# A change to a kernel

A Trainium2 kernel in raw Bass. Each change is traced through the code before it is run; then its result is given, and at the end why.

## The inputs

The reference program's inputs, by name, type and shape:

~~~text
x: float32 [64, 128, 256]
adj: float32 [64, 128, 128]
L0_gnn_W_q: float32 [256, 256]
L0_gnn_b_q: float32 [256]
L0_gnn_W_k: float32 [256, 256]
L0_gnn_b_k: float32 [256]
L0_gnn_W_v: float32 [256, 256]
L0_gnn_b_v: float32 [256]
L0_gnn_w_g: float32 [512]
L0_gnn_b_g: float32 []
L1_gnn_Wq: float32 [256, 256]
L1_gnn_bq: float32 [256]
L1_gnn_Wk: float32 [256, 256]
L1_gnn_bk: float32 [256]
L1_gnn_Wc: float32 [256, 256]
L1_gnn_gamma: float32 [256]
L1_gnn_beta: float32 [256]
L2_gnn_fc_w: float32 [256, 256]
L2_gnn_fc_b: float32 [256]
L2_gnn_q_w: float32 [1, 256]
L2_gnn_q_b: float32 [1]
L2_gnn_k_w: float32 [1, 256]
L2_gnn_k_b: float32 [1]
L3_gnn_Wq: float32 [256, 256]
L3_gnn_bq: float32 [256]
L3_gnn_Wk: float32 [256, 256]
L3_gnn_bk: float32 [256]
L3_gnn_Wv: float32 [256, 256]
L3_gnn_bv: float32 [256]
L3_gnn_Wo: float32 [256, 256]
L3_gnn_bo: float32 [256]
L3_gnn_gamma: float32 [256]
L3_gnn_beta: float32 [256]
~~~

## The kernel

This version passes the check below. Parts that the changes do not touch are left out, as marked.

~~~python
# ... lines 1 to 3 stand in the diff
P = 128
D = 256
C = D // P
H = 8
R = 4
HD = D // H
G = 4
U = 2
BANK = 512
LN_EPS = 1e-5
LOG_EPS = 1e-9
ADJ_MIN = 1e-8
# ... lines 16 to 60 stand in the diff
               L3_Wq, L3_bq, L3_Wk, L3_bk, L3_Wv, L3_bv, L3_Wo, L3_bo, L3_gamma, L3_beta, out):
    fp32, fp32r = mybir.dt.float32, mybir.dt.float32r
    ALU, ACT, AX = mybir.AluOpType, mybir.ActivationFunctionType, mybir.AxisListType
    QUADS = x.shape[0] // G
# ... lines 65 to 67 left out
    with ctx:
        def sb(name, shape, dt=fp32):
            return ctx.enter_context(nc.sbuf_tensor(name, shape, dt))
        def sem(name):
# ... lines 72 to 103 stand in the diff
        b3o = sb("b3o", [P, D])
# ... lines 105 to 122 left out
        x_in = sb("x_in", [P, G, D])
# ... lines 124 to 136 stand in the diff
        far1, far2 = sb("far1", [P, G, P]), sb("far2", [P, G, P])
        x1r = sb("x1r", [P, G, D])
        tT = sb("tT", [P, C, G, P])
        y1 = sb("y1", [P, G, D + 1])
# ... lines 141 to 147 stand in the diff
        m2, s2, e2, p2, p2T = (sb(n, [P, G, P]) for n in ("m2", "s2", "e2", "p2", "p2T"))
        nm2, sum2, rs2 = sb("nm2", [P, G]), sb("sum2", [P, G]), sb("rs2", [P, G])
# ... lines 150 to 165 stand in the diff
                                            for k in ("lnv", "rsta", "rstb", "rstc", "rstd", "nmr"))
        eps_col = sb("eps_col", [P, 1])
        weights_in = sem("weights_in")
        ident_done = sem("ident_done")
        const_done = sem("const_done")
        setup_full = sem("setup_full")
# ... lines 172 to 188 stand in the diff
        rst_done = {n: sem(f"rst_done{n}") for n in "13"}
        norm_done = {n: sem(f"norm_done{n}") for n in "13"}
        zn_done = {n: sem(f"zn_done{n}") for n in "13"}
        chain = {n: sem(f"dve_chain{n}") for n in "ABC"}
        act_chain = {n: sem(f"act_chain{n}") for n in "13"}
        pool_chain = sem("pool_chain")
        passed = sem("passed")
        out_ready = sem("out_ready")
# ... lines 197 to 203 stand in the diff
            emit(first)
            emit(second)
# ... lines 206 to 220 stand in the diff
        @block.sync
# ... lines 222 to 235 stand in the diff
                    need(eng, cols_done, q)
                    eng.dma_start(x_in[:, :, :], quad(graphs, q)).then_inc(x_loaded, 16)
                    eng.dma_start(adjA[:, :, :], quad(edges, q)).then_inc(adjA_loaded, 16)
                if "B" in step.stations:
# ... lines 240 to 252 stand in the diff
            eng.wait_ge(pool_chain, 1)
            eng.affine_select(out=ident[:, :], in_=ident[:, :], compare_op=ALU.not_equal, fill=1.0,
                              base=0, pattern=[[-1, P]], channel_multiplier=1).then_inc(ident_done, 1)
            def work(step):
                if "B" in step.stations:
                    q = step.quad["B"]
                    eng.wait_ge(edge_done, q + 1)
                    eng.sem_inc(passed, 1)
                    eng.tensor_scalar(far1[:, :, :], edge[:, :, :], -1.0, MASKED1, ALU.add, ALU.mult)\
                       .then_inc(far_done, 1)
                    eng.wait_ge(adjB_loaded, 16 * (q + 1))
                    eng.sem_inc(passed, 1)
                    eng.tensor_scalar(far2[:, :, :], adjB[:, :, :], -1.0, MASKED2, ALU.add, ALU.mult)\
                       .then_inc(far_done, 1)
                if "C" in step.stations:
                    q = step.quad["C"]
                    eng.wait_ge(zn_done["3"], q + 1)
                    need(eng, stored, 16 * q)
                    eng.tensor_tensor(o3[:, :, :], zn3[:, :, :], g3[:, :].unsqueeze(1).broadcast_to([P, G, D]),
                                      ALU.mult).then_inc(pool_chain, 1)
# ... lines 273 to 294 stand in the diff
                for g in range(G):
                    act(e[:, g, :], s[:, g, :], ACT.Exp, bias=nm[:, g:g + 1],
                        accum_out=sums[:, g:g + 1]).then_inc(exp_, 1)
            def norm(step, st, k, z, zn):
# ... lines 299 to 306 left out
                for g in range(G):
                    last = act(zn[:, g, :], z[:, g, :], ACT.Identity, bias=nmr[k][:, g:g + 1],
                               scale=rstd[k][:, g:g + 1])
                last.then_inc(zn_done[k], 1)
            flat = lambda t, c: t[:, c].rearrange("p g i -> p (g i)")
            def work(step):
                for s in step.order:
                    c = int(s[-1]) if s[-1].isdigit() else 0
                    if s in ("a_xT0", "a_xT1"):
                        need(eng, x1_done, 4 * step.quad["A"])
                        take(step, s, lambda ps: act(flat(xT, c), ps, ACT.Copy))
                    elif s == "a_AT":
                        take(step, s, lambda ps: act(wT0[:, :, :].rearrange("p g i -> p (g i)"), ps, ACT.Identity,
                                                     bias=eps_col[:, 0:1]))
                    elif s in ("a_Q0", "a_Q1"):
# ... lines 322 to 328 stand in the diff
                        take(step, s, lambda ps: act(x1r[:, U * c:U * c + U, :].rearrange("p g d -> p (g d)"), ps,
                                                     ACT.Copy))
                    elif s in ("b_t0", "b_t1"):
# ... lines 332 to 339 stand in the diff
                        take(step, s, lambda ps: act(p1T[:, :, :].rearrange("p g i -> p (g i)"), ps, ACT.Copy))
                    elif s == "b_ln1":
                        norm(step, "B", "1", z1, zn1)
# ... lines 343 to 349 left out
                    elif s == "b_P2T":
                        take(step, s, lambda ps: act(p2T[:, :, :].rearrange("p g i -> p (g i)"), ps, ACT.Copy))
                    elif s in ("c_Q0", "c_Q1"):
# ... lines 353 to 362 stand in the diff
        @block.vector
# ... lines 364 to 374 stand in the diff
            eng.tensor_scalar_mul(b0q_scaled[:, :], b0q[:, :], SCALE)
            eng.tensor_scalar_mul(b3q_scaled[:, :], b3q[:, :], SCALE)
            for n, name in enumerate(SETUP):
# ... lines 378 to 391 left out
                elif name == "cqk2":
                    ins = eng.tensor_tensor(cqk2[:, :], ps[:, 0:2], qkb2[:, :], ALU.add)
                elif name == "b3o":
                    ins = eng.tensor_tensor(b3o[:, :], ps[:, 0:D], b3o[:, :], ALU.add)
                ins.then_inc(setup_out, 1)
            def work(step):
                links = {st: 0 for st in step.stations}
                def link(st, ins):
                    links[st] += 1
                    ins.then_inc(chain[st], 1)
                    eng.wait_ge(chain[st], LINKS[st] * step.quad[st] + links[st])
                def begin(job):
# ... lines 404 to 441 stand in the diff
                    for g in range(G):
                        ins = eng.bn_stats(stats[k][:, g, :], z[:, g, :])
                    link(st, ins)
                    eng.sem_inc(passed, 1)
# ... lines 446 to 459 left out
                for s in step.order:
# ... lines 461 to 466 left out
                    elif s == "a_cols":
                        b, n = step.turn("a_V3")
                        eng.wait_ge(taken[b], n)
                        eng.tensor_scalar(ac[:, :, 0], v0[:, :, D], b0g[:, 0:1], None, ALU.add)
# ... lines 471 to 491 stand in the diff
                        link("B", eng.tensor_scalar(rr1[:, :], y1[:, :, D], r1[:, 0:1], None, ALU.add))
                        eng.wait_ge(far_done, 2 * step.quad["B"] + 2)
                        b, n, ps = begin(s)
                        for g in range(G):
                            ins = eng.scalar_tensor_tensor(out=s1[:, g, :], in0=ps[:, g * P:(g + 1) * P],
# ... lines 497 to 501 left out
                    elif s == "b_soft1":
                        eng.wait_ge(exp1, G * (step.quad["B"] + 1))
                        link("B", eng.reciprocal(rs1[:, :], sum1[:, :]))
                        for g in range(G):
                            ins = eng.scalar_tensor_tensor(out=p1[:, g, :], in0=e1[:, g, :], scalar=rs1[:, g:g + 1],
                                                           in1=edge[:, g, :], op0=ALU.mult, op1=ALU.mult)
                        ins.then_inc(p1_done, 1)
                    elif s in ("b_ctx0", "b_ctx1"):
# ... lines 510 to 517 stand in the diff
                    elif s == "b_ln1":
                        for b, n in step.turns(("b_ctx0", "b_ctx1")):
                            eng.wait_ge(taken[b], n)
# ... lines 521 to 527 left out
                    elif s == "b_kb":
                        b, n, ps = begin(s)
                        eng.wait_ge(qk_done, step.quad["B"] + 1)
                        for g in range(G):
                            ins = eng.scalar_tensor_tensor(out=m2[:, g, :], in0=ps[:, g * P:(g + 1) * P],
# ... lines 533 to 536 left out
                        link("B", eng.scalar_tensor_tensor(out=s2[:, :, :], in0=m2[:, :, :], scalar=LEAK,
                                                           in1=m2[:, :, :], op0=ALU.mult, op1=ALU.max))
# ... lines 539 to 544 left out
                    elif s in ("b_o0", "b_o1"):
                        b, n, ps = begin(s)
                        eng.scalar_tensor_tensor(out=x3T[:, c].rearrange("p g i -> p (g i)"), in0=ps,
                                                 scalar=b2[:, c:c + 1],
                                                 in1=x2T[:, c].rearrange("p g i -> p (g i)"),
                                                 op0=ALU.add, op1=ALU.add).then_inc(taken[b], 1)
                    elif s == "c_AT":
# ... lines 552 to 568 stand in the diff
                    elif s == "c_ln3":
                        for b, n in step.turns(("c_O0", "c_O1")):
                            eng.wait_ge(taken[b], n)
# ... lines 572 to 575 left out
        def _(eng):
            mm = eng.matmul
# ... lines 578 to 580 left out
            for n, name in enumerate(SETUP):
# ... lines 582 to 585 left out
                for k in range(C):
                    part = slice(k * P, (k + 1) * P)
# ... lines 588 to 596 left out
                    elif name == "b3o":
                        last = mm(ps[:, 0:D], b3v[:, k:k + 1].broadcast_to([P, P]), W3oT[:, k, :], **two)
                if name in ("u1", "v1", "qk2"):
                    w, b, width = {"u1": (W1kT, b1q, 1), "v1": (W1qT, b1k, 1), "qk2": (W2, qk2, 2)}[name]
                    for c in range(C):
                        for k in range(C):
                            rhs = b[:, k, :] if width == 2 else b[:, k:k + 1]
                            last = mm(ps[:, c * width:(c + 1) * width], w[:, k, c * P:(c + 1) * P], rhs,
# ... lines 605 to 607 left out
            def work(step):
                def begin(job, *inputs):
                    b, n = step.turn(job)
                    need(eng, taken[b], n - 1)
                    for other, m in step.turns(inputs):
                        if other != b:
                            eng.wait_ge(taken[other], m)
                    return b, general[b]
                def ready(*jobs):
                    for b, n in step.turns(jobs):
                        eng.wait_ge(taken[b], n)
# ... lines 619 to 625 stand in the diff
                    for k in range(C):
                        last = mm(ps, w[:, k, c * P:(c + 1) * P], src[:, k].rearrange("p g i -> p (g i)"),
                                  start=k == 0, stop=k == C - 1)
                    last.then_inc(full[b], 1)
                def project(job, src, graphs, w, width, *inputs):
                    b, ps = begin(job, *inputs)
                    for n, g in enumerate(graphs):
                        for k in range(C):
# ... lines 634 to 694 stand in the diff
                    chunk = slice(c * P, (c + 1) * P)
# ... lines 696 to 704 left out
                    elif s[:3] == "a_V":
                        project(s, xT, [c], W0v, D + 2)
# ... lines 707 to 725 stand in the diff
                        turn_in(s, [x1T[:, k, U * c + g, :] for g in range(U) for k in range(C)])
                    elif s in ("b_t0", "b_t1"):
                        project_T(s, W1qk, c, x1T)
                    elif s[:3] == "b_y":
                        project(s, x1T, [c], W1c, D + 1)
                    elif s == "b_S":
                        b, ps = begin(s, "b_t0", "b_t1")
                        for g in range(G):
                            for k in range(C):
                                last = mm(ps[:, g * P:(g + 1) * P], tT[:, k, g, :], x1T[:, k, g, :],
# ... lines 736 to 740 left out
                    elif s in ("b_ctx0", "b_ctx1"):
                        b, ps = begin(s, "b_PT", f"b_y{U * c + 1}")
                        for g in range(U):
                            last = mm(ps[:, g * D:(g + 1) * D], p1T[:, U * c + g, :], y1[:, U * c + g, 0:D],
# ... lines 745 to 757 left out
                    elif s in ("b_o0", "b_o1"):
                        b, ps = begin(s, "b_P2T")
                        for g in range(G):
# ... lines 761 to 776 stand in the diff
        'L1_gnn_gamma', 'L1_gnn_beta', 'L2_gnn_fc_w', 'L2_gnn_fc_b', 'L2_gnn_q_w', 'L2_gnn_q_b',
        'L2_gnn_k_w', 'L2_gnn_k_b', 'L3_gnn_Wq', 'L3_gnn_bq', 'L3_gnn_Wk', 'L3_gnn_bk', 'L3_gnn_Wv',
        'L3_gnn_bv', 'L3_gnn_Wo', 'L3_gnn_bo', 'L3_gnn_gamma', 'L3_gnn_beta']
def kernel(**inputs):
# ... lines 781 to 791 left out
    shape = _np.asarray(inputs["x"]).shape
# ... lines 793 to 796 left out
~~~

## The check

Each version is built for the chip and then run in the instruction-level simulator with its race detector on. The run must end, and the outputs must be finite and agree with the reference within bounds. A version can fail by a data race, a semaphore race, a deadlock, NaN or inf, wrong values, a read of memory that it has not written, or a refusal by the build. The simulator fills memory that was never written with NaN and refuses most reads of bytes that still belong to an earlier tile.

## Change 1, to the kernel above

~~~diff
--- before.py
+++ after.py
@@ -1,3 +1,4 @@
+import re
 from contextlib import ExitStack
 import concourse.bass as bass
 from concourse import mybir
@@ -16,45 +17,68 @@
 MASKED1 = 1e18
 MASKED2 = 1e9
 LEAK = 0.01
-ORDER = [
-    "a_xT0", "a_xT1", "a_AT", "b_mask", "a_Q0", "a_K0", "a_Q1", "a_K1", "b_xr0", "b_xr1",
-    "a_V0", "a_V1", "a_V2", "a_V3", "a_cols", "b_t0", "b_t1", "a_rows0", "a_rows1",
-    "A0_scores", "b_y0", "b_y1", "b_y2", "b_y3", "A0_shift", "b_S",
-    "c_AT", "c_Q0", "c_K0", "c_Q1", "c_K1", "C0_scores", "b_soft1",
-    "c_V0", "c_V1", "C0_shift", "A0_out", "b_PT", "A1_scores", "b_ctx0", "b_ctx1", "b_ln1",
-    "c_xr0", "c_xr1", "A1_shift", "C0_out", "b_xT0", "b_xT1", "C1_scores",
-    "b_f0", "b_f1", "b_f2", "b_f3", "b_qk", "C1_shift", "A1_out", "b_kb", "b_soft2", "c_O0",
-    "C1_out", "b_P2T", "c_O1", "c_ln3", "b_o0", "b_o1",
-]
-NO_BANK = ("scores", "shift", "mask", "cols", "soft1", "soft2", "ln1", "ln3", "qk")
-def jobs_of(step):
-    if step.endswith("_out"):
-        return [step[:2] + "_av", step[:2] + "_sum"]
-    return [] if step.endswith(NO_BANK) else [step]
+TILES = G * C
+def tile_slots(station, work):
+    order = []
+    for n in range(TILES):
+        before, after = work.get(n, ((), ()))
+        order += [f"{station}_score{n}"]
+        if n % C == 0 and n:
+            order += [f"{station}_out{n // C - 1}"]
+        order += [*before, f"{station}_shift{n}", *after, f"{station}_turn{n}"]
+    return order
+ORDER = (
+    ["a_xT0", "a_xT1"]
+    + tile_slots("C", {
+        0: (["a_Q0"], ["b_xr0", "b_xr1"]),
+        1: (["b_t0"], ["b_t1"]),
+        2: (["b_y0"], ["b_S", "b_y1"]),
+        3: (["b_y2"], ["b_y3", "b_mask"]),
+        4: (["b_soft1", "b_PT"], ["a_K0"]),
+        5: (["b_ctx0"], ["b_ctx1", "b_ln1"]),
+        6: (["a_V0"], ["a_V1", "a_AT"]),
+        7: (["a_V2", "a_V3"], ["a_cols", "a_Q1"]),
+    })
+    + ["a_rows0", "a_rows1", "C_out3", "b_xT0", "b_xT1"]
+    + tile_slots("A", {
+        0: (["a_K1"], ["b_f0"]),
+        1: (["b_f1"], ["b_f2", "b_f3"]),
+        2: (["b_qk", "b_kb"], ["c_O0"]),
+        3: (["b_soft2", "b_P2T"], ["b_o0", "b_o1"]),
+        4: (["c_O1", "c_ln3"], ["c_Q0"]),
+        5: (["c_K0"], ["c_V0"]),
+        6: (["c_Q1"], ["c_AT"]),
+        7: (["c_K1"], ["c_V1"]),
+    })
+    + ["c_xr0", "c_xr1", "A_out3"]
+)
+NO_BANK = re.compile(r"[AC]_(score|shift|turn)|b_mask|a_cols|b_soft|b_ln|c_ln|b_qk")
+BANKS = 4
+STATION = {"c_Q": "B", "c_K": "B", "c_V": "B", "c_A": "B", "c_x": "B"}
 class Step:
     def __init__(self, stations, t, before):
         self.stations = stations
-        self.order = [s for s in ORDER if s[0].upper() in stations]
+        self.order = [s for s in ORDER if STATION.get(s[:3], s[0].upper()) in stations]
         self.quad = {"A": t, "B": t - 1, "C": t - 2}
-        jobs = [j for s in self.order for j in jobs_of(s)]
-        self.units = [s[:2] for s in self.order if s.endswith("_scores")]
-        self.place = {j: (n % 2, n // 2 + 1) for n, j in enumerate(jobs)}
-        self.banks = ((len(jobs) + 1) // 2, len(jobs) // 2)
+        jobs = [s for s in self.order if not NO_BANK.match(s)]
+        self.tiled = [s[0] for s in self.order if s.endswith("_score0")]
+        self.place = {j: (n % BANKS, n // BANKS + 1) for n, j in enumerate(jobs)}
+        self.jobs = [len(range(b, len(jobs), BANKS)) for b in range(BANKS)]
         self.before = before
     def after(self, steps=1):
-        return (self.before[0] + steps * self.banks[0], self.before[1] + steps * self.banks[1],
-                self.before[2] + steps * len(self.units))
+        jobs, tiles = self.before
+        return ([n + steps * m for n, m in zip(jobs, self.jobs)], tiles + steps * TILES * len(self.tiled))
     def turn(self, job):
         bank, n = self.place[job]
-        return bank, self.before[bank] + n
+        return bank, self.before[0][bank] + n
     def turns(self, jobs):
         last = {}
         for job in jobs:
             bank, n = self.place[job]
             last[bank] = max(n, last.get(bank, 0))
-        return [(bank, self.before[bank] + n) for bank, n in last.items()]
-    def unit(self, u):
-        return self.before[2] + self.units.index(u)
+        return [(bank, self.before[0][bank] + n) for bank, n in last.items()]
+    def tile(self, station, n):
+        return self.before[1] + TILES * self.tiled.index(station) + n
 def gnn_kernel(nc, x, adj, L0_W_q, L0_b_q, L0_W_k, L0_b_k, L0_W_v, L0_b_v, L0_w_g, L0_b_g,
                L1_Wq, L1_bq, L1_Wk, L1_bk, L1_Wc, L1_gamma, L1_beta,
                L2_fc_w, L2_fc_b, L2_q_w, L2_q_b, L2_k_w, L2_k_b,
@@ -72,32 +96,33 @@
             return ctx.enter_context(nc.semaphore(name))
         psum = ctx.enter_context(nc.psum_tensor("psum", [P, 8 * BANK], fp32))
         bank = lambda n: psum[:, n * BANK:(n + 1) * BANK]
-        scores = [bank(r).rearrange("p (g c j) -> p g c j", g=U, c=C) for r in range(R)]
-        turned = [bank(4 + b).rearrange("p (r i) -> p r i", r=R) for b in range(2)]
-        general = [bank(6), bank(7)]
+        scores = [bank(n).rearrange("p (r j) -> p r j", r=R) for n in range(2)]
+        turned = [bank(2 + n).rearrange("p (r i) -> p r i", r=R) for n in range(2)]
+        general = [bank(4 + n) for n in range(BANKS)]
         ident = sb("ident", [P, P])
         ident_r = sb("ident_r", [P, P], fp32r)
         ones = sb("ones", [P, HD])
         as_rows = lambda w: w.rearrange("(c p) n -> p c n", p=P)
         as_cols = lambda b: b.rearrange("(c p) -> p c", p=P)
         spread = lambda b: b.rearrange("(a n) -> a n", a=1).broadcast_to([P, b.shape[0]])
+        z1, zn1, z3, zn3, o3 = (sb(n, [P, G, D]) for n in ("z1", "zn1", "z3", "zn3", "o3"))
+        raw = lambda t, n: t[:, C * n:C * (n + 1), :]
         W0q, W0k = sb("W0q", [P, C, D]), sb("W0k", [P, C, D])
         W0v = sb("W0v", [P, C, D + 2])
         b0q, b0k, b0v, b0g = sb("b0q", [P, C]), sb("b0k", [P, C]), sb("b0v", [P, C]), sb("b0g", [P, 1])
         b0q_scaled = sb("b0q_scaled", [P, C])
-        W1q, W1k = sb("W1q", [P, C, D]), sb("W1k", [P, C, D])
-        W1qT, W1kT = sb("W1qT", [P, C, D]), sb("W1kT", [P, C, D])
+        W1q, W1k, W1qT, W1kT = raw(z3, 0), raw(z3, 1), raw(zn1, 0), raw(zn1, 1)
         W1qk = sb("W1qk", [P, C, D])
         W1c = sb("W1c", [P, C, D + 1])
         b1q, b1k = sb("b1q", [P, C]), sb("b1k", [P, C])
         u1 = sb("u1", [P, C])
         r1 = sb("r1", [P, 1])
         g1, be1 = sb("g1", [P, C]), sb("be1", [P, C])
-        W2 = sb("W2", [P, C, D])
+        W2 = raw(zn3, 0)
         W2T = sb("W2T", [P, C, D + 2])
         b2, qk2 = sb("b2", [P, C]), sb("qk2", [P, C, 2])
         qkb2, cqk2 = sb("qkb2", [P, 2]), sb("cqk2", [P, 2])
-        W3q, W3k, W3v, W3o = (sb(f"W3{n}", [P, C, D]) for n in "qkvo")
+        W3q, W3k, W3v, W3o = raw(zn3, 1), raw(o3, 0), raw(o3, 1), raw(z1, 0)
         W3qT, W3kT, W3vT, W3oT = (sb(f"W3{n}T", [P, C, D]) for n in "qkvo")
         b3q, b3k, b3v = sb("b3q", [P, C]), sb("b3k", [P, C]), sb("b3v", [P, C])
         b3q_scaled = sb("b3q_scaled", [P, C])
@@ -124,13 +149,14 @@
         adjA = sb("adjA", [P, G, P])
         xT = sb("xT", [P, C, G, P])
         wT0 = sb("wT0", [P, G, P])
-        qT0, kT0 = sb("qT0", [P, C, G, P]), sb("kT0", [P, C, G, P])
+        qT0 = sb("qT0", [P, C, G, P])
+        kD0 = sb("kD0", [P, C, G, R, P])
         v0 = sb("v0", [P, G, D + 2])
         ac = sb("ac", [P, G, 2])
         ac_hi = sb("ac_hi", [P, G, 2], fp32r)
         ac_lo = sb("ac_lo", [P, G, 2])
-        cols = [sb("cols_i", [P, G, R, HD]), sb("cols_j", [P, G, R, HD])]
-        rows = [sb("rows_i", [P, G, P], fp32r), sb("rows_j", [P, G, P], fp32r)]
+        cols = [sb("cols_i", [P, G, 4]), sb("cols_j", [P, G, 4])]
+        rows = [sb("rows_i", [4, G, P], fp32r), sb("rows_j", [4, G, P], fp32r)]
         x1T = sb("x1T", [P, C, G, P])
         adjB = sb("adjB", [P, G, P])
         edge = sb("edge", [P, G, P])
@@ -141,7 +167,6 @@
         rr1 = sb("rr1", [P, G])
         s1, e1, p1, p1T = (sb(n, [P, G, P]) for n in ("s1", "e1", "p1", "p1T"))
         nm1, sum1, rs1 = sb("nm1", [P, G]), sb("sum1", [P, G]), sb("rs1", [P, G])
-        z1, zn1 = sb("z1", [P, G, D]), sb("zn1", [P, G, D])
         x2T = sb("x2T", [P, C, G, P])
         f2 = sb("f2", [P, G, D + 2])
         qk = sb("qk", [P, G, 2])
@@ -150,16 +175,15 @@
         x3T = sb("x3T", [P, C, G, P])
         adjC = sb("adjC", [P, G, P])
         wT3 = sb("wT3", [P, G, P])
-        qT3, kT3 = sb("qT3", [P, C, G, P]), sb("kT3", [P, C, G, P])
+        qT3, kD3 = sb("qT3", [P, C, G, P]), sb("kD3", [P, C, G, R, P])
         v3 = sb("v3", [P, G, D])
         x3r = sb("x3r", [P, G, D])
         oT = sb("oT", [P, C, G, P])
-        z3, zn3, o3 = sb("z3", [P, G, D]), sb("zn3", [P, G, D]), sb("o3", [P, G, D])
-        negmax = sb("negmax", [P, R, U * C], fp32r)
-        expS = [sb(f"expS{n}", [P, R, U, C, P]) for n in range(2)]
-        pT = sb("pT", [P, R, U * C, P])
-        rinv = sb("rinv", [P, BANK])
-        onorm = sb("onorm", [P, U, C, P])
+        negmax = sb("negmax", [P, 2, R], fp32r)
+        expS = sb("expS", [P, 2, R, P])
+        pT = sb("pT", [P, R, 2 * C, P])
+        rinv = sb("rinv", [P, C, P])
+        onorm = sb("onorm", [P, C, P])
         stats = {n: sb(f"stats{n}", [P, G, 6]) for n in "13"}
         mv = {n: sb(f"mv{n}", [P, G, 2]) for n in "13"}
         lnv, rst0, rst1, rst2, rstd, nmr = ({n: sb(f"{k}{n}", [P, G]) for n in "13"}
@@ -172,17 +196,20 @@
         setup_out = sem("setup_out")
         x_loaded, adjA_loaded, adjB_loaded, adjC_loaded = (sem(n) for n in ("x_in_s", "adjA_s", "adjB_s", "adjC_s"))
         stored = sem("stored")
-        full = [sem("full0"), sem("full1")]
-        taken = [sem("taken0"), sem("taken1")]
+        full = [sem(f"full{b}") for b in range(BANKS)]
+        taken = [sem(f"taken{b}") for b in range(BANKS)]
         scored = sem("scored")
         negmaxed = sem("negmaxed")
         shifted = sem("shifted")
         exped = sem("exped")
-        t_full = [sem("t_full0"), sem("t_full1")]
-        t_taken = [sem("t_taken0"), sem("t_taken1")]
+        t_full = sem("t_full")
+        t_taken = sem("t_taken")
         cols_done = sem("cols_done")
         x1_done = sem("x1_done")
         edge_done, far_done = sem("edge_done"), sem("far_done")
+        x3r_done = sem("x3r_done")
+        proj3_done = sem("proj3_done")
+        wT3_done = sem("wT3_done")
         negmax1, exp1, p1_done = sem("negmax1"), sem("exp1"), sem("p1_done")
         negmax2, exp2, p2_done, qk_done = sem("negmax2"), sem("exp2"), sem("p2_done"), sem("qk_done")
         var_done = {n: sem(f"var_done{n}") for n in "13"}
@@ -197,7 +224,7 @@
         def need(eng, s, v):
             if not (isinstance(v, int) and v <= 0):
                 eng.wait_ge(s, v)
-        first = Step("A", 0, (0, 0, 0))
+        first = Step("A", 0, ([0] * BANKS, 0))
         second = Step("AB", 1, first.after())
         STEADY = QUADS - 2
         def steps(eng, emit):
@@ -206,15 +233,15 @@
             base = second.after()
             probe = Step("ABC", 2, base)
             with eng.Fori(0, STEADY) as n:
-                before = tuple(b + n * (a - b) for b, a in zip(base, probe.after()))
-                emit(Step("ABC", n + 2, before))
+                jobs = [b + n * m for b, m in zip(base[0], probe.jobs)]
+                emit(Step("ABC", n + 2, (jobs, base[1] + n * TILES * len(probe.tiled))))
             late = Step("BC", QUADS, probe.after(STEADY))
             emit(late)
             emit(Step("C", QUADS + 1, late.after()))
         SETUP = ["W1qT0", "W1qT1", "W1kT0", "W1kT1", "W2T0", "W2T1", "W3qT0", "W3qT1", "W3kT0", "W3kT1",
                  "W3vT0", "W3vT1", "W3oT0", "W3oT1", "W1qk0", "W1qk1", "u1", "v1", "r1", "qk2", "cqk2", "b3o"]
         after_setup = len(SETUP)
-        LINKS = {"A": 2, "B": 9, "C": 5}
+        LINKS = {"A": 2 + G, "B": 9, "C": 5 + G}
         transposed = {"W1qT": (W1q, W1qT), "W1kT": (W1k, W1kT), "W2T": (W2, W2T), "W3qT": (W3q, W3qT),
                       "W3kT": (W3k, W3kT), "W3vT": (W3v, W3vT), "W3oT": (W3o, W3oT)}
         block = ctx.enter_context(nc.Block())
@@ -222,14 +249,10 @@
         def _(eng):
             graphs = x.rearrange("b p d -> p b d")
             edges = adj.rearrange("b i j -> i b j")
-            results = out.rearrange("b p d -> p b d")
             def quad(view, q):
                 return view[:, bass.ds(q * G, G), :]
             for dst, src in WEIGHTS:
                 eng.dma_start(dst, src, allow_slow_non_contiguous=True).then_inc(weights_in, 16)
-            def store(q):
-                eng.wait_ge(out_ready, q + 1)
-                eng.dma_start(quad(results, q), o3[:, :, :]).then_inc(stored, 16)
             def transfers(step):
                 if "A" in step.stations:
                     q = step.quad["A"]
@@ -240,13 +263,9 @@
                     q = step.quad["B"]
                     need(eng, far_done, 2 * q)
                     eng.dma_start(adjB[:, :, :], quad(edges, q)).then_inc(adjB_loaded, 16)
-                if "C" in step.stations:
-                    q = step.quad["C"]
-                    need(eng, var_done["3"], q)
+                    need(eng, wT3_done, q)
                     eng.dma_start(adjC[:, :, :], quad(edges, q)).then_inc(adjC_loaded, 16)
-                    store(q)
             steps(eng, transfers)
-            eng.wait_ge(stored, 16 * QUADS)
         @block.gpsimd
         def _(eng):
             eng.memset(ident[:, :], 0.0).then_inc(pool_chain, 1)
@@ -273,22 +292,28 @@
                     eng.wait_ge(pool_chain, q + 2)
                     eng.tensor_tensor(o3[:, :, :], o3[:, :, :], be3[:, :].unsqueeze(1).broadcast_to([P, G, D]),
                                       ALU.add).then_inc(out_ready, 1)
+                    eng.wait_ge(out_ready, q + 1)
+                    eng.sem_inc(passed, 1)
+                    eng.dma_start(results[:, bass.ds(q * G, G), :], o3[:, :, :]).then_inc(stored, 16)
+            results = out.rearrange("b p d -> p b d")
             eng.wait_ge(weights_in, 16 * len(WEIGHTS))
             steps(eng, work)
+            eng.wait_ge(stored, 16 * QUADS)
         @block.scalar
         def _(eng):
+            eng.preload_act_table_set("natural_log_exp_and_others")
             eng.wait_ge(setup_out, after_setup)
             act = eng.activation
             def take(step, job, ins_of):
                 b, n = step.turn(job)
                 eng.wait_ge(full[b], n)
                 ins_of(general[b]).then_inc(taken[b], 1)
-            def exps(step, u):
-                n = step.unit(u)
-                e = expS[step.units.index(u) % 2]
+            def blocks(k_blocks, c, ps, bias):
                 for r in range(R):
-                    eng.wait_ge(shifted, R * n + r + 1)
-                    act(e[:, r], scores[r], ACT.Exp).then_inc(exped, 1)
+                    lanes = slice(HD * r, HD * (r + 1))
+                    last = act(k_blocks[lanes, c, :, r, :], ps[lanes, :].rearrange("p (g j) -> p g j", g=G),
+                               ACT.Identity, bias=bias[lanes, c:c + 1])
+                return last
             def soft(step, e, s, nm, sums, negmaxed_, exp_):
                 q = step.quad["B"]
                 eng.wait_ge(negmaxed_, q + 1)
@@ -322,7 +347,7 @@
                         take(step, s, lambda ps: act(flat(qT0, c), ps, ACT.Identity, bias=b0q_scaled[:, c:c + 1],
                                                      scale=SCALE))
                     elif s in ("a_K0", "a_K1"):
-                        take(step, s, lambda ps: act(flat(kT0, c), ps, ACT.Identity, bias=b0k[:, c:c + 1]))
+                        take(step, s, lambda ps: blocks(kD0, c, ps, b0k))
                     elif s[:3] == "a_V":
                         take(step, s, lambda ps: act(v0[:, c, :], ps[:, 0:D + 2], ACT.Copy))
                     elif s in ("b_xr0", "b_xr1"):
@@ -332,8 +357,10 @@
                         take(step, s, lambda ps: act(flat(tT, c), ps, ACT.Identity, bias=u1[:, c:c + 1]))
                     elif s[:3] == "b_y":
                         take(step, s, lambda ps: act(y1[:, c, :], ps[:, 0:D + 1], ACT.Copy))
-                    elif s in ("A0_shift", "A1_shift", "C0_shift", "C1_shift"):
-                        exps(step, s[:2])
+                    elif s[2:7] == "shift":
+                        n = step.tile(s[0], c)
+                        eng.wait_ge(shifted, n + 1)
+                        act(expS[:, c % 2], scores[c % 2], ACT.Exp).then_inc(exped, 1)
                     elif s == "b_soft1":
                         soft(step, e1, s1, nm1, sum1, negmax1, exp1)
                     elif s == "b_PT":
@@ -353,10 +380,14 @@
                         take(step, s, lambda ps: act(flat(qT3, c), ps, ACT.Identity, bias=b3q_scaled[:, c:c + 1],
                                                      scale=SCALE))
                     elif s in ("c_K0", "c_K1"):
-                        take(step, s, lambda ps: act(flat(kT3, c), ps, ACT.Identity, bias=b3k[:, c:c + 1]))
+                        take(step, s, lambda ps: blocks(kD3, c, ps, b3k))
                     elif s in ("c_V0", "c_V1"):
                         take(step, s, lambda ps: act(v3[:, U * c:U * c + U, :].rearrange("p g d -> p (g d)"), ps,
                                                      ACT.Copy))
+                        if c == 1:
+                            for b, n in step.turns(("c_Q0", "c_Q1", "c_K0", "c_K1", "c_V0", "c_V1")):
+                                eng.wait_ge(taken[b], n)
+                            eng.sem_inc(proj3_done, 1)
                     elif s == "c_ln3":
                         norm(step, "C", "3", z3, zn3)
             steps(eng, work)
@@ -364,11 +395,10 @@
         def _(eng):
             eng.memset(ones[:, :], 1.0)
             eng.memset(eps_col[:, :], LOG_EPS)
-            eng.memset(cols[0][:, :, :, :], 0.0)
-            eng.memset(cols[1][:, :, :, :], 0.0).then_inc(const_done, 1)
-            eng.wait_ge(const_done, 1)
-            eng.memset(cols[0][:, :, :, 0:2], 1.0)
-            eng.memset(cols[1][:, :, :, 2:4], 1.0)
+            eng.memset(cols[0][:, :, :], 1.0)
+            eng.memset(cols[1][:, :, :], 1.0)
+            eng.memset(kD0[:, :, :, :, :], 0.0)
+            eng.memset(kD3[:, :, :, :, :], 0.0).then_inc(const_done, 1)
             eng.wait_ge(ident_done, 1)
             eng.tensor_copy(ident_r[:, :], ident[:, :]).then_inc(const_done, 1)
             eng.wait_ge(weights_in, 16 * len(WEIGHTS))
@@ -404,38 +434,34 @@
                     b, n = step.turn(job)
                     eng.wait_ge(full[b], n)
                     return b, n, general[b]
-                def maxima(u):
-                    n = step.unit(u)
-                    eng.wait_ge(scored, n + 1)
-                    eng.reduce_max(negmax[:, :, :].rearrange("p r k -> p (r k)"),
-                                   psum[:, 0:R * BANK].rearrange("p (k j) -> p k j", j=P),
-                                   axis=AX.X, negate=True).then_inc(negmaxed, 1)
-                def weigh(u):
-                    n = step.unit(u)
-                    w = wT0 if u[0] == "A" else wT3
-                    for k in range(U * C):
-                        g = U * int(u[1]) + k // C
-                        eng.wait_ge(t_full[k % 2], 2 * n + k // 2 + 1)
-                        eng.tensor_tensor(pT[:, :, k, :], turned[k % 2],
-                                          w[:, g, :].unsqueeze(1).broadcast_to([P, R, P]),
-                                          ALU.mult).then_inc(t_taken[k % 2], 1)
-                def attended(u):
-                    h = int(u[1])
-                    bs, ns, sums = begin(u + "_sum")
-                    eng.reciprocal(rinv[:, :], sums).then_inc(taken[bs], 1)
-                    eng.wait_ge(taken[bs], ns)
-                    ba, na, values = begin(u + "_av")
-                    as_unit = lambda t: t.rearrange("p (g c i) -> p g c i", g=U, c=C)
-                    if u[0] == "C":
-                        eng.tensor_tensor(oT[:, :, U * h:U * h + U, :].rearrange("p c g i -> p g c i"),
-                                          as_unit(values), as_unit(rinv[:, :]), ALU.mult).then_inc(taken[ba], 1)
+                def ready(*jobs):
+                    for b, n in step.turns(jobs):
+                        eng.wait_ge(taken[b], n)
+                def maxima(st, n):
+                    eng.wait_ge(scored, step.tile(st, n) + 1)
+                    eng.reduce_max(negmax[:, n % 2, :], scores[n % 2], axis=AX.X, negate=True)\
+                       .then_inc(negmaxed, 1)
+                def weigh(st, n):
+                    w = wT0 if st == "A" else wT3
+                    if n == 0 and st == "A":
+                        ready("a_AT")
+                    eng.wait_ge(t_full, step.tile(st, n) + 1)
+                    eng.tensor_tensor(pT[:, :, n % (2 * C), :], turned[n % 2],
+                                      w[:, n // C, :].unsqueeze(1).broadcast_to([P, R, P]),
+                                      ALU.mult).then_inc(t_taken, 1)
+                def attended(s, st, g):
+                    b, n, ps = begin(s)
+                    both = ps.rearrange("p (t c i) -> p t c i", t=2, c=C)
+                    link(st, eng.reciprocal(rinv[:, :, :], both[:, 1]))
+                    if st == "C":
+                        eng.tensor_tensor(oT[:, :, g, :], both[:, 0], rinv[:, :, :], ALU.mult)\
+                           .then_inc(taken[b], 1)
                         return
-                    eng.tensor_tensor(onorm[:, :, :, :], as_unit(values), as_unit(rinv[:, :]),
-                                      ALU.mult).then_inc(taken[ba], 1)
-                    eng.wait_ge(taken[ba], na)
+                    eng.tensor_tensor(onorm[:, :, :], both[:, 0], rinv[:, :, :], ALU.mult).then_inc(taken[b], 1)
+                    eng.wait_ge(taken[b], n)
                     for c in range(C):
-                        eng.scalar_tensor_tensor(out=x1T[:, c, U * h:U * h + U, :], in0=onorm[:, :, c, :],
-                                                 scalar=b0v[:, c:c + 1], in1=xT[:, c, U * h:U * h + U, :],
+                        eng.scalar_tensor_tensor(out=x1T[:, c, g, :], in0=onorm[:, c, :],
+                                                 scalar=b0v[:, c:c + 1], in1=xT[:, c, g, :],
                                                  op0=ALU.add, op1=ALU.add).then_inc(x1_done, 1)
                 def statistics(st, k, z):
                     q = step.quad[st]
@@ -471,21 +497,21 @@
                         link("A", eng.tensor_copy(ac[:, :, 1], v0[:, :, D + 1]))
                         link("A", eng.tensor_copy(ac_hi[:, :, :], ac[:, :, :]))
                         hi = ac_hi[:, :, :].bitcast(fp32)
-                        tiles = lambda t, n: t[:, :, n:n + 1].broadcast_to([P, G, R])
-                        eng.tensor_copy(cols[0][:, :, :, 2], tiles(hi, 0))
-                        eng.tensor_tensor(cols[0][:, :, :, 3], tiles(ac, 0), tiles(hi, 0), ALU.subtract)
-                        eng.tensor_copy(cols[1][:, :, :, 0], tiles(hi, 1))
-                        eng.tensor_tensor(cols[1][:, :, :, 1], tiles(ac, 1), tiles(hi, 1), ALU.subtract)\
+                        eng.tensor_copy(cols[0][:, :, 2], hi[:, :, 0])
+                        eng.tensor_tensor(cols[0][:, :, 3], ac[:, :, 0], hi[:, :, 0], ALU.subtract)
+                        eng.tensor_copy(cols[1][:, :, 0], hi[:, :, 1])
+                        eng.tensor_tensor(cols[1][:, :, 1], ac[:, :, 1], hi[:, :, 1], ALU.subtract)\
                            .then_inc(cols_done, 1)
                     elif s in ("a_rows0", "a_rows1"):
                         b, n, ps = begin(s)
-                        eng.tensor_copy(rows[c][:, :, :].rearrange("p g i -> p (g i)"), ps)\
+                        eng.tensor_copy(rows[c][:, :, :].rearrange("p g i -> p (g i)"), ps[0:4, :])\
                            .then_inc(taken[b], 1)
-                    elif s in ("A0_scores", "A1_scores", "C0_scores", "C1_scores"):
-                        maxima(s[:2])
-                    elif s in ("A0_out", "A1_out", "C0_out", "C1_out"):
-                        weigh(s[:2])
-                        attended(s[:2])
+                    elif s[2:7] == "score":
+                        maxima(s[0], c)
+                    elif s[2:6] == "turn":
+                        weigh(s[0], c)
+                    elif s[1:5] == "_out":
+                        attended(s, s[0], c)
                     elif s == "b_S":
                         b, n = step.turn("b_y3")
                         eng.wait_ge(taken[b], n)
@@ -510,8 +536,7 @@
                         b, n, ps = begin(s)
                         if c == 0:
                             need(eng, zn_done["1"], step.quad["B"])
-                            bx, nx = step.turn("b_xr1")
-                            eng.wait_ge(taken[bx], nx)
+                            ready("b_xr0", "b_xr1")
                         eng.tensor_tensor(z1[:, U * c:U * c + U, :].rearrange("p g d -> p (g d)"), ps,
                                           x1r[:, U * c:U * c + U, :].rearrange("p g d -> p (g d)"), ALU.add)\
                            .then_inc(taken[b], 1)
@@ -552,17 +577,21 @@
                         b, n, ps = begin(s)
                         eng.tensor_scalar_max(wT3[:, :, :].rearrange("p g i -> p (g i)"), ps, ADJ_MIN)\
                            .then_inc(taken[b], 1)
+                        ready(s)
+                        eng.sem_inc(wT3_done, 1)
                     elif s in ("c_xr0", "c_xr1"):
                         b, n, ps = begin(s)
                         eng.tensor_tensor(x3r[:, U * c:U * c + U, :], ps.rearrange("p (g d) -> p g d", g=U),
                                           b3o[:, :].unsqueeze(1).broadcast_to([P, U, D]), ALU.add)\
                            .then_inc(taken[b], 1)
+                        if c == 1:
+                            ready("c_xr0", "c_xr1")
+                            eng.sem_inc(x3r_done, 1)
                     elif s in ("c_O0", "c_O1"):
                         b, n, ps = begin(s)
                         if c == 0:
                             need(eng, zn_done["3"], step.quad["C"])
-                            bx, nx = step.turn("c_xr1")
-                            eng.wait_ge(taken[bx], nx)
+                            eng.wait_ge(x3r_done, step.quad["C"] + 1)
                         eng.tensor_tensor(z3[:, U * c:U * c + U, :].rearrange("p g d -> p (g d)"), ps,
                                           x3r[:, U * c:U * c + U, :].rearrange("p g d -> p (g d)"), ALU.add)\
                            .then_inc(taken[b], 1)
@@ -619,7 +648,7 @@
                 def turn_in(job, parts):
                     b, ps = begin(job)
                     for n, part in enumerate(parts):
-                        last = eng.transpose(ps[:, n * P:(n + 1) * P], part, ident[:, :])
+                        last = eng.transpose(ps[0:part.shape[-1], n * P:(n + 1) * P], part, ident[:, :])
                     last.then_inc(full[b], 1)
                 def project_T(job, w, c, src, *inputs):
                     b, ps = begin(job, *inputs)
@@ -634,61 +663,40 @@
                             last = mm(ps[:, n * width:(n + 1) * width], src[:, k, g, :], w[:, k, 0:width],
                                       start=k == 0, stop=k == C - 1)
                     last.then_inc(full[b], 1)
-                def score(u):
-                    n, h = step.unit(u), int(u[1])
-                    qT, kT = (qT0, kT0) if u[0] == "A" else (qT3, kT3)
-                    need(eng, exped, R * n)
-                    if u[0] == "A":
-                        for g in range(U):
-                            for r in range(R):
-                                lanes = slice(HD * r, HD * r + 4)
-                                mm(scores[r][:, g], rows[0][lanes, U * h + g, :],
-                                   rows[1][lanes, U * h + g, :].unsqueeze(1).broadcast_to([4, C, P]),
-                                   start=g == 0, stop=False, skip_group_check=True)
-                    for g in range(U):
-                        for c in range(C):
-                            for r in range(R):
-                                lanes = slice(HD * r, HD * (r + 1))
-                                last = mm(scores[r][:, g, c, :], qT[lanes, c, U * h + g, :],
-                                          kT[lanes, c, U * h + g, :],
-                                          start=u[0] == "C" and g == 0 and c == 0, stop=False,
-                                          skip_group_check=True)
-                    last.then_inc(scored, 1)
-                def shift(u):
-                    eng.wait_ge(negmaxed, step.unit(u) + 1)
+                def score(st, n):
+                    g, c, out = n // C, n % C, bank(n % 2)
+                    qT, kD = (qT0, kD0) if st == "A" else (qT3, kD3)
+                    need(eng, exped, step.tile(st, n) - 1)
+                    if st == "A":
+                        mm(out, rows[0][:, g, :], rows[1][:, g, :].unsqueeze(1).broadcast_to([4, R, P]),
+                           start=True, stop=False, skip_group_check=True)
+                    mm(out, qT[:, c, g, :], kD[:, c, g].rearrange("p r j -> p (r j)"),
+                       start=st == "C", stop=False, skip_group_check=True).then_inc(scored, 1)
+                def shift(st, n):
+                    eng.wait_ge(negmaxed, step.tile(st, n) + 1)
+                    mm(bank(n % 2), ident_r[:, :], negmax[:, n % 2, :].unsqueeze(2).broadcast_to([P, R, P]),
+                       start=False, stop=True, skip_group_check=True).then_inc(shifted, 1)
+                def turn(st, n):
+                    eng.wait_ge(exped, step.tile(st, n) + 1)
+                    need(eng, t_taken, step.tile(st, n) - 1)
                     for r in range(R):
-                        mm(bank(r), ident_r[:, :], negmax[:, r, :].unsqueeze(2).broadcast_to([P, U * C, P]),
-                           start=False, stop=True, skip_group_check=True).then_inc(shifted, 1)
-                def attend(u):
-                    n, h = step.unit(u), int(u[1])
-                    e, v = expS[step.units.index(u) % 2], (v0 if u[0] == "A" else v3)
-                    eng.wait_ge(exped, R * (n + 1))
-                    def turn(k):
-                        need(eng, t_taken[k % 2], 2 * n + k // 2)
+                        last = eng.transpose(turned[n % 2][:, r, :], expS[:, n % 2, r, :], ident[:, :])
+                    last.then_inc(t_full, 1)
+                def attend(s, st, g):
+                    v = v0 if st == "A" else v3
+                    b, ps = begin(s)
+                    eng.wait_ge(t_taken, step.tile(st, C * g) + C)
+                    first = C * (g % 2)
+                    for c in range(C):
                         for r in range(R):
-                            last = eng.transpose(turned[k % 2][:, r, :], e[:, r, k // C, k % C, :], ident[:, :])
-                        last.then_inc(t_full[k % 2], 1)
-                    def values(k):
-                        eng.wait_ge(t_taken[k % 2], 2 * n + k // 2 + 1)
-                        for r in range(R):
-                            col = (k % C) * P + HD * r
-                            last = mm(av[HD * r:HD * (r + 1), k * P:(k + 1) * P],
-                                      v[:, U * h + k // C, col:col + HD], pT[:, r, k, :], start=True, stop=True)
-                        return last
-                    turn(0)
-                    turn(1)
-                    ba, av = begin(u + "_av")
-                    values(0)
-                    turn(2)
-                    values(1)
-                    turn(3)
-                    values(2)
-                    values(3).then_inc(full[ba], 1)
-                    bs, sums = begin(u + "_sum")
+                            col = c * P + HD * r
+                            mm(ps[HD * r:HD * (r + 1), c * P:(c + 1) * P], v[:, g, col:col + HD],
+                               pT[:, r, first + c, :], start=True, stop=True)
                     for r in range(R):
-                        last = mm(sums[HD * r:HD * (r + 1), :], ones[:, :],
-                                  pT[:, r, :, :].rearrange("p k i -> p (k i)"), start=True, stop=True)
-                    last.then_inc(full[bs], 1)
+                        last = mm(ps[HD * r:HD * (r + 1), C * P:2 * C * P], ones[:, :],
+                                  pT[:, r, first:first + C, :].rearrange("p c i -> p (c i)"),
+                                  start=True, stop=True)
+                    last.then_inc(full[b], 1)
                 qA, qB, qC = (step.quad[st] for st in "ABC")
                 for s in step.order:
                     c = int(s[-1]) if s[-1].isdigit() else 0
@@ -707,19 +715,23 @@
                     elif s in ("a_rows0", "a_rows1"):
                         if c == 0:
                             eng.wait_ge(cols_done, qA + 1)
-                        turn_in(s, [cols[c][:, g].rearrange("p r n -> p (r n)") for g in range(G)])
-                    elif s in ("A0_scores", "A1_scores"):
-                        if s[1] == "0":
-                            ready("a_Q0", "a_Q1", "a_K0", "a_K1", "a_rows0", "a_rows1")
-                        score(s[:2])
-                    elif s in ("C0_scores", "C1_scores"):
-                        if s[1] == "0":
-                            ready("c_Q0", "c_Q1", "c_K0", "c_K1")
-                        score(s[:2])
-                    elif s.endswith("_shift"):
-                        shift(s[:2])
-                    elif s in ("A0_out", "A1_out", "C0_out", "C1_out"):
-                        attend(s[:2])
+                        turn_in(s, [cols[c][:, g, :] for g in range(G)])
+                    elif s[2:7] == "score":
+                        if s == "A_score0":
+                            ready("a_Q0", "a_K0", "a_rows0", "a_rows1")
+                        elif s == "A_score1":
+                            ready("a_Q1", "a_K1")
+                        elif s == "C_score0":
+                            eng.wait_ge(proj3_done, qC + 1)
+                        score(s[0], c)
+                    elif s[2:7] == "shift":
+                        shift(s[0], c)
+                    elif s[2:6] == "turn":
+                        turn(s[0], c)
+                    elif s[1:5] == "_out":
+                        if s == "A_out0":
+                            ready("a_V0", "a_V1", "a_V2", "a_V3")
+                        attend(s, s[0], c)
                     elif s in ("b_xr0", "b_xr1"):
                         if c == 0:
                             eng.wait_ge(x1_done, 2 * C * (qB + 1))
@@ -761,16 +773,16 @@
                             last = mm(ps[:, g * P:(g + 1) * P], f2[:, g, chunk], p2T[:, g, :], start=True, stop=True)
                         last.then_inc(full[b], 1)
                     elif s == "c_AT":
-                        eng.wait_ge(adjC_loaded, 16 * (qC + 1))
+                        eng.wait_ge(adjC_loaded, 16 * (qB + 1))
                         turn_in(s, [adjC[:, g, :] for g in range(G)])
                     elif s in ("c_Q0", "c_Q1", "c_K0", "c_K1"):
-                        project_T(s, W3qT if s[2] == "Q" else W3kT, c, x3T)
+                        project_T(s, W3qT if s[2] == "Q" else W3kT, c, x3T, "b_o0", "b_o1")
                     elif s in ("c_V0", "c_V1"):
                         project(s, x3T, [U * c, U * c + 1], W3vT, D)
                     elif s in ("c_xr0", "c_xr1"):
                         turn_in(s, [x3T[:, k, U * c + g, :] for g in range(U) for k in range(C)])
                     elif s in ("c_O0", "c_O1"):
-                        project(s, oT, [U * c, U * c + 1], W3oT, D, f"C{c}_av")
+                        project(s, oT, [U * c, U * c + 1], W3oT, D, f"C_out{U * c}", f"C_out{U * c + 1}")
             steps(eng, work)
 _INS = ['x', 'adj', 'L0_gnn_W_q', 'L0_gnn_b_q', 'L0_gnn_W_k', 'L0_gnn_b_k', 'L0_gnn_W_v', 'L0_gnn_b_v',
         'L0_gnn_w_g', 'L0_gnn_b_g', 'L1_gnn_Wq', 'L1_gnn_bq', 'L1_gnn_Wk', 'L1_gnn_bk', 'L1_gnn_Wc',
~~~

### Trace

1. Hunks in order.
- `ORDER` is rebuilt from `tile_slots`: eight tiles for C, then eight for A, with A/B/C jobs slotted between. `STATION` moves `c_Q/c_K/c_V/c_A/c_x` into station B.
- `Step`: four general banks (`n % BANKS`), per-bank counts, a tile counter.
- PSUM: `scores` are banks 0-1, `turned` 2-3, `general` 4-7.
- SBUF: raw weights alias `z3, zn1, zn3, o3, z1`. `kD0/kD3` replace `kT0/kT3`; `cols`, `rows`, `negmax`, `expS`, `rinv`, `onorm` are reshaped.
- Semaphores: four `full/taken`, single `t_full/t_taken`, new `x3r_done`, `proj3_done`, `wT3_done`.
- `LINKS` A and C grow by G. The store moves from sync to gpsimd.
- Scalar, vector and tensor handlers work per tile. `c_AT` now waits on quad B.

2. Space. `kD0` and `kD3` are 16 KiB each against 4 KiB, so +24 KiB. Nine raw weight tensors give back 18 KiB, `expS` 12, `cols` about 4, `rinv` and `onorm` 2. The total shrinks, so space is no issue.

3. Are the aliased raw weights overwritten while still needed? `z1` holds W3o, `zn1` holds W1qT/W1kT. The setup matmuls read them, and the vector engine passes a `full`-type result for each setup job before `work`. Scalar has `eng.wait_ge(setup_out, after_setup)`. First writes of z1/zn1 come in station B, well after setup.

4. Tile rings, from C tile 0. `score(n)` writes bank n%2 after `need(eng, exped, step.tile(st, n) - 1)`: tile 2 waits for exped 1, so tile 0 has been read out. `turn(n)` waits `t_taken >= n-1`: tile 2 needs tile 0 weighed. `pT` slot n%4 is rewritten at n=4, after `attended(0)` in slot 2 waited on `full`, which follows the reads of slots 0-1. `negmax` slot 0 is rewritten at n=2 after `scored` 3, issued behind `shift(0)` on the PE, whose matmuls complete in program order per the Trainium skill's TensorE page. These rings close.

5. `attended`: `link(st, eng.reciprocal(...))` waits on its own completion. Four calls per quad match the `+ G` in `LINKS`. A then waits `taken[b]` before reading `onorm`, so the same-engine read is guarded.

6. Station B taking `c_Q0`: `project_T(..., "b_o0", "b_o1")`. `begin` waits on `taken` of both, or through `n - 1` when the bank is shared. `kD3` is rewritten by scalar after the PE's `c_K0`, issued behind all `C_score` matmuls. `C_score0` of the next step waits `proj3_done`, raised after six `taken` waits. These moved reads have writers.

7. Operands: `rows` is [4, G, P], contracted over 4 partitions, broadcast to R×P = 512 columns, one bank. The score matmul is K=128, N=512. `turn_in` writes `ps[0:4]` for `cols`, and the copy takes `ps[0:4, :]`. Legal as far as printed.

8. Now the new order against the vector handlers. With tile 2 given as `(["b_y0"], ["b_S", "b_y1"])` and tile 3 as `(["b_y2"], ["b_y3", "b_mask"])`, the order with C present is: C_score2, C_out0, b_y0, C_shift2, b_S, b_y1, C_turn2, C_score3, C_out-none, b_y2, C_shift3, b_y3, b_mask, C_turn3. The former list had b_mask near the front and all four `b_y` before `b_S`.

9. What does the vector engine do at `b_S`? It runs `b, n = step.turn("b_y3")`, `eng.wait_ge(taken[b], n)`. That is a job standing later than `b_S` in the same step. Does the vector engine's stop there hold back b_y3?

10. Step "ABC" (t = 2). Vector is parked at `b_S`, before `C_turn2` and `C_score3`. So `maxima("C", 3)` has not run, and `negmaxed` stands at `tile(C,3)`, one short. The PE continues: b_S, b_y1, C_turn2 (its exps come from scalar), C_score3 (exped has tile 1), b_y2, then `shift("C", 3)` with `eng.wait_ge(negmaxed, step.tile(st, n) + 1)`. It blocks. `b_y3` lies behind that on the PE queue, so `full` for b_y3 is never raised, scalar never takes it, and vector never leaves `b_S`. A closed cycle: vector waits on scalar, scalar on PE, PE on vector.

11. Could banks or scalar break it? Scalar takes b_y3 only after its own `C_shift3` entry, `eng.wait_ge(shifted, n + 1)`, which the same stopped PE shift feeds. No other instruction raises `negmaxed`. Nothing breaks the cycle.

12. Does an earlier step stop already? In "AB" (t = 1) no C tiles exist, so the PE issues b_S, b_y1, b_y2, b_y3 in four successive banks; none needs b_S's bank freed, and the b_y3 wait is met. Next comes `eng.wait_ge(far_done, 2 * step.quad["B"] + 2)` = 2. Both `far_done` increments sit on gpsimd behind `eng.wait_ge(edge_done, q + 1)`. `edge_done` belongs to the mask, and `b_mask` now follows `b_S`. Its handler is in left-out lines. If it runs on vector, the engine waits for its own later instruction, and the hang comes already at t = 1. Step 10 stands without that.

13. Other places. The `adjC` load uses `need(eng, wT3_done, q)` and `c_AT` waits `16 * (qB + 1)`; counts match per B quad. Gpsimd's store waits `out_ready`, and `need(eng, stored, 16 * q)` guards `o3`. `x3r` is rewritten by `c_xr` after `c_O1` in vector order, and `x3r_done` is raised behind `taken` waits.

14. Weighing: the rings, aliases and moved c-jobs hold in the printed lines. The placement of `b_S` ahead of `b_y3` with `C_score3` between forms a cycle on every schedule, and the mask's placement probably forms one a step sooner. No earlier race or illegal operand was found. The forecast is a hang.

Verdict before the run: it deadlocks (chance of passing: 4 in 100).

### Result

The version failed with a data race.

~~~text
RaceCondition: Single-core race (core 0)
WRITE(xT) without proper synchronization with prior op READ(xT) which is DVE instruction #71, but this WRITE is only synchronized with DVE instructions through #70.
Prior Instruction I-874 : DVE TensorScalarPtr wait:S[taken0]>=5 out=[dt.float32@x1T_set+384:[[1024, 128], [1, 128]]] in=[dt.float32@onorm_set:[[256, 128], [1, 128]], dt.float32@b0v_set:[[2, 128], [1, 1]], dt.float32@xT_set+384:[[1024, 128], [1, 128]]] op0=AluOpType.add reverse0=False op1=AluOpType.add reverse1=False apply_transpose=False is_tensor_scalar_addr=False is_scalar_tensor_tensor=True is_tensor_tensor_scan=False negate_second_output=False  update:S[x1_done]++1
Current Instruction I-253 : ACT Activation wait:S[full0]>=6 out=[dt.float32@xT_set:[[1024, 128], [1, 512]]] in=[dt.float32@psum_set+2048:[[4096, 128], [1, 512]], 0, 1, 0] func=ActivationFunctionType.Copy  update:S[taken0]++1
~~~

## Trying a fix

The prior instruction, DVE #71, is `attended` reading `xT` at +384, graph 3 with c 0. The current one is scalar's next `a_xT0`, waiting `full0>=6` and covered through DVE #70. The change calls `attended` once per graph: G * C = 8 increments of `x1_done` per quad, formerly two units times C, or 4. `need(eng, x1_done, 4 * step.quad["A"])` therefore passes after graph 1. The PE's `2 * C * (qB + 1)` before `b_xr0` has the same slip. Both waits must count TILES, 8, per quad; the producer's count is right. Separately, trace steps 8 to 12 hold about the new order: vector's `b_S` waits for the later `b_y3`, and for `far_done`, likely fed by vector's later `b_mask`. `b_S` belongs behind both.

~~~diff
--- before.py
+++ after.py
@@ -33,6 +33,6 @@
         0: (["a_Q0"], ["b_xr0", "b_xr1"]),
         1: (["b_t0"], ["b_t1"]),
-        2: (["b_y0"], ["b_S", "b_y1"]),
-        3: (["b_y2"], ["b_y3", "b_mask"]),
+        2: (["b_y0"], ["b_y1"]),
+        3: (["b_y2"], ["b_y3", "b_mask", "b_S"]),
         4: (["b_soft1", "b_PT"], ["a_K0"]),
         5: (["b_ctx0"], ["b_ctx1", "b_ln1"]),
@@ -339,5 +339,5 @@
                     c = int(s[-1]) if s[-1].isdigit() else 0
                     if s in ("a_xT0", "a_xT1"):
-                        need(eng, x1_done, 4 * step.quad["A"])
+                        need(eng, x1_done, TILES * step.quad["A"])
                         take(step, s, lambda ps: act(flat(xT, c), ps, ACT.Copy))
                     elif s == "a_AT":
@@ -735,5 +735,5 @@
                     elif s in ("b_xr0", "b_xr1"):
                         if c == 0:
-                            eng.wait_ge(x1_done, 2 * C * (qB + 1))
+                            eng.wait_ge(x1_done, TILES * (qB + 1))
                         turn_in(s, [x1T[:, k, U * c + g, :] for g in range(U) for k in range(C)])
                     elif s in ("b_t0", "b_t1"):
~~~

Both `x1_done` waits now cover all eight increments, so `xT` is rewritten and `x1T` read only after graph 3. Vector reaches `b_S` after `maxima` of C tile 3 and after the mask, and `b_soft1` still follows in tile 4. Bank places shift by one for four jobs, but `place` supplies every count. No space is added. The remaining risk is a fault in left-out handlers that the early race hid. Chance of passing: 77 in 100.

The patched version passed the check.

The run confirms the three hunks together; none was tested alone, and the patched version was not run on a chip. The patch cures the early waits and the printed `b_S` cycle, giving up only the change's early place for `b_S`. That `b_mask` feeds `far_done` from vector was a guess at left-out lines. "Bank places shift by one for four jobs" is false: three move by one, `b_S` by three.

## Why change 1 failed

A wait orders a write after a read only if its count takes in the reader's increment or one that is ordered after the read. The message reports that this order was missing; before the change the waits counted a whole quad. The Trainium skill's architecture overview calls engines independent and unsynchronized access a real hazard, so a chip is exposed to wrong data too, if timing lets ACT overtake. Second, an in-order engine must not wait for work that needs its own later instructions.

The trace in hindsight. Step 5 is true in what it says but incomplete. It counted the four `attended` calls against `LINKS` but passed over `.then_inc(x1_done, 1)` in the same function. No step visited `need(eng, x1_done, 4 * step.quad["A"])` or `eng.wait_ge(x1_done, 2 * C * (qB + 1))`. Step 14 found no earlier race, and the run showed one.

The cycle of step 10 follows from the printed code, but it belongs to t = 2, and no run reached it: the race comes first, at the start of t = 1. Step 12's earlier stop, which rests on a left-out handler, likewise lies behind the `a_xT0` of t = 1. The patched version removes both orders by placing `b_S` after `b_y3` and `b_mask`. Step 6 is wrong in one count: `step.turns` keeps only the last job of each bank, so `proj3_done` is raised after at most four `taken` waits, not six. Those waits still cover all six jobs.

To carry over. When a loop that increments a semaphore changes from units to single graphs, recount the increments per round and compare every wait on that semaphore, including waits in lines the diff leaves unchanged.
